# A change to a kernel

A Trainium2 kernel in Tile. Each change is traced through the code before it is run; then its result is given, and at the end why.

## The inputs

From the reference program:

~~~python
kernel_name = 'mk_adj_preln_d4_adj_256_d86bb6'
~~~

The reference program's inputs, by name, type and shape:

~~~text
x: float32 [128, 64, 256]
adj: float32 [64, 64]
L0_gnn_W1: float32 [512, 256]
L0_gnn_b1: float32 [512]
L0_gnn_g1: float32 [512]
L0_gnn_be1: float32 [512]
L0_gnn_W2: float32 [256, 512]
L0_gnn_b2: float32 [256]
L0_gnn_g2: float32 [256]
L0_gnn_be2: float32 [256]
L1_gnn_Wg0: float32 [256, 256]
L1_gnn_bg0: float32 [256]
L1_gnn_Wg1: float32 [256, 256]
L1_gnn_bg1: float32 [256]
L1_gnn_Wih: float32 [4, 1024, 256]
L1_gnn_Whh: float32 [4, 1024, 256]
L1_gnn_bih: float32 [4, 1024]
L1_gnn_bhh: float32 [4, 1024]
L2_gnn_Wqkv: float32 [256, 768]
L2_gnn_Wo: float32 [256, 256]
L3_gnn_W: float32 [256, 768]
~~~

## The kernel

This version passes the check below. Parts that the changes do not touch are left out, as marked.

~~~python
from contextlib import ExitStack
import concourse.bass as bass
import concourse.tile as tile
from concourse import mybir
from concourse.masks import make_identity
from concourse._compat import with_exitstack
F32 = mybir.dt.float32
AF = mybir.ActivationFunctionType
OP = mybir.AluOpType
AX = mybir.AxisListType
P = 128
EPS = 1e-5
# ... lines 13 to 36 left out
):
    nc = tc.nc
    B, T, D = x.shape
    H0 = w1t.shape[1]
    KD = D // P
# ... lines 42 to 44 left out
    SKIP = wih_t.shape[0]
    HEADS = 4
    HD = D // HEADS
    CH = 512
    NJ = CH // P
    NB = CH // T
    NCH = B * T // CH
    SUP = 2
    Q = P // 32
    assert 2 * T == P and D == 2 * P and HD * 2 == P and NCH % SUP == 0
# ... lines 55 to 57 left out
    res = ctx.enter_context(tc.tile_pool(name="res", bufs=1))
    small = ctx.enter_context(tc.tile_pool(name="small", bufs=4))
    def pool(name, bufs, side="left"):
        stack = ExitStack()
        return stack.enter_context(tc.tile_pool(name=name, bufs=bufs, side=side,
                                                reuse_waits="tile")), stack.close
    psum = []
    def banks_of(stage, **tags):
        if psum:
            psum.pop()[2]()
        stack = ExitStack()
        psum.append((stack.enter_context(tc.tile_pool(name=stage, bufs=1, space=bass.MemoryType.PSUM,
                                                      reuse_waits="tile")), tags, stack.close))
    def bank(name, tag="ps"):
        return psum[0][0].tile([P, CH], F32, tag=tag, name=name, bufs=psum[0][1][tag])
# ... lines 73 to 77 left out
    def rsqrt(dst, src, eps):
        nc.gpsimd.tensor_scalar(dst, src, eps, None, op0=OP.add)
        nc.gpsimd.tensor_tensor(dst, dst, mhalf[:, : dst.shape[1]], OP.pow)
# ... lines 81 to 89 left out
    def degrees(setup, others):
# ... lines 91 to 96 left out
        rsqrt(dinv, deg, 1.0)
        return dinv
    def normalized(setup, an, dinv):
        rows = setup.tile([P, P], F32, name="rows")
        nc.vector.tensor_scalar(rows, an, dinv, None, op0=OP.mult)
        pt = bank("pt_ahat")
        nc.tensor.transpose(pt[:, :P], rows, ident)
        return pt
    def masks(setup):
        causal = setup.tile([P, P], F32, name="causal")
        nc.gpsimd.affine_select(
            out=causal, in_=adj_bd, pattern=[[-1, P]], compare_op=OP.is_ge, fill=NEG, base=0,
            channel_multiplier=1,
        )
        for e in range(2):
            r = slice(e * T, (e + 1) * T)
            nc.vector.tensor_copy(mask2[r, :], causal[r, r])
            for i in range(2):
                nc.vector.tensor_scalar(mask3[r, i * T : (i + 1) * T], adj_bd[r, r], 0.0, NEG,
                                        op0=OP.is_equal, op1=OP.mult)
    def keep_busy(n, name):
        ps = bank(f"idle_{name}")
        for i in range(n):
            nc.tensor.transpose(ps[:, :P], ident, ident)
    def ln_stats(src, name, tiles=range(NJ)):
        n = len(tiles)
        st = small.tile([P, n, 6], F32, tag=f"ln_st{n}", name=f"st_{name}")
        mv = small.tile([P, n, 2], F32, tag=f"ln_mv{n}", name=f"mv_{name}")
        for i, j in enumerate(tiles):
            nc.vector.bn_stats(st[:, i, :], src[:, j, :])
            nc.vector.bn_aggr(mv[:, i, :], st[:, i, :])
        rstd = small.tile([P, n], F32, tag=f"ln_rstd{n}", name=f"rstd_{name}")
        rsqrt(rstd, mv[:, :, 1], EPS)
        return mv, rstd
    def ln_moments(src, name, tiles):
        n = len(tiles)
        st = small.tile([P, n, 6], F32, tag=f"ln_st{n}", name=f"st_{name}")
        mv = small.tile([P, n, 2], F32, tag=f"ln_mv{n}", name=f"mv_{name}")
        for i, j in enumerate(tiles):
            nc.vector.bn_stats(st[:, i, :], src[:, j, :])
            nc.vector.bn_aggr(mv[:, i, :], st[:, i, :])
            yield
        rstd = small.tile([P, n], F32, tag=f"ln_rstd{n}", name=f"rstd_{name}")
        rsqrt(rstd, mv[:, :, 1], EPS)
        yield mv, rstd
    def ln_apply(dst, src, mv, rstd, name, tiles=range(NJ), by_pool=False):
        n = len(tiles)
        nmr = small.tile([P, n], F32, tag=f"ln_nmr{n}", name=f"nmr_{name}")
        if by_pool:
            nc.gpsimd.tensor_tensor(nmr, mv[:, :, 0], rstd, OP.mult)
            nc.gpsimd.tensor_scalar(nmr, nmr, -1.0, None, op0=OP.mult)
        else:
            nc.vector.scalar_tensor_tensor(nmr, mv[:, :, 0], -1.0, rstd, op0=OP.mult, op1=OP.mult)
# ... lines 150 to 159 stand in the diff
            if j % 2:
                yield
    def half(r):
        return slice(r * T, (r + 1) * T)
    def aggregate(src, mat, name):
        banks = [bank(f"agg{e}_{name}").rearrange("p (k j t) -> p k j t", j=NJ, t=T) for e in range(2)]
        for j in range(NJ):
            for k in range(KD):
                for i in range(2):
                    for e in range(2):
                        f = slice(k * P + i * T, k * P + (i + 1) * T)
                        nc.tensor.matmul(banks[e][half(i), k, j, :], src[half(e), j, f],
                                         mat[half(e), half(e)], start=True, stop=True)
        return [ps.rearrange("p k j t -> p (k j) t") for ps in banks]
    def to_channels(dst, src, name):
        for k in range(KD):
            ps = bank(f"tc{k}_{name}")
            pv = ps.rearrange("p (a r h n) -> p h r a n", a=Q, r=2, h=2)
            for j in range(NJ):
                nc.tensor.transpose(pv[:, j // 2, j % 2], src[:, j, k * P : (k + 1) * P], ident)
            if k % 2 == 0:
                nc.vector.tensor_copy(dst[:, k, :], ps)
            else:
                nc.scalar.copy(dst[:, k, :], ps)
    def to_tokens(src, name):
        banks = [bank(f"at{h}_{name}") for h in range(NJ // 2)]
        for j in range(NJ):
            for k in range(KD):
                f = j % 2 * D + k * P
                nc.tensor.transpose(banks[j // 2][:, f : f + P], src(k, j), ident)
        return banks
    dram = ctx.enter_context(tc.tile_pool(name="dram", bufs=4, space=bass.MemoryType.DRAM))
    def put(mid, name, tag="far", bufs=12):
        far = dram.tile([P, Q, CH * KD // Q], F32, tag=tag, name=f"far_{name}", bufs=bufs)
        nc.sync.dma_start(far, mid)
        return far
    def get(dst, far):
        src = far.rearrange("(a t) b n -> b t a n", a=Q)
        for b in range(Q):
            nc.sync.dma_start(dst[b * 32 : (b + 1) * 32], src[b])
    def reorder(dst, far, pairs):
        for i in range(2):
            for e in range(2):
                q = 2 * i + e if pairs else 2 * e + i
                v = far.rearrange("(x y n) (z r) d -> x y n z (r d)", x=2, y=2, r=2)
                v = v.rearrange("e h n t d -> e t n h d") if pairs else v.rearrange(
# ... lines 206 to 214 left out
    def add_squares(dst, base, src):
        for h in range(2):
# ... lines 217 to 219 left out
            nc.vector.tensor_add(part(dst), part(base), src[:, q].rearrange("p q (n c) -> p q n c", c=32))
    def bn_steps(stats, bn, pool, name, biased):
        n = stats.shape[1]
        mv = pool.tile([P, n, 2], F32, name=f"mv_{name}")
        sc = pool.tile([P, n], F32, name=f"sc_{name}")
        sh = pool.tile([P, n], F32, name=f"sh_{name}")
        for m in range(n):
            one = slice(m, m + 1)
            nc.vector.bn_aggr(mv[:, m, :], stats[:, m, :, :].rearrange("p c s -> p (c s)"))
            rsqrt(sc[:, one], mv[:, m, 1:2], EPS)
            yield
            if not biased:
                nc.vector.tensor_add(mv[:, m, 0:1], mv[:, m, 0:1], bn[:, 0, one])
            nc.vector.tensor_mul(sc[:, one], sc[:, one], bn[:, 1, one])
            nc.vector.tensor_mul(sh[:, one], mv[:, m, 0:1], sc[:, one])
            nc.vector.tensor_sub(sh[:, one], bn[:, 2, one], sh[:, one])
            if not biased:
                nc.vector.scalar_tensor_tensor(sh[:, one], bn[:, 0, one], sc[:, one], sh[:, one],
                                               op0=OP.mult, op1=OP.add)
            yield sc, sh
# ... lines 240 to 257 left out
    z1, z1whole, h1, hs, aggs = {}, {}, {}, {}, {}
# ... lines 259 to 266 left out
    def shift0(c, late):
        for mv, rstd in late:
            nmr = small.tile([P, NJ], F32, tag=f"ln_nmr{NJ}", name=f"nmr_a{c}")
            nc.gpsimd.tensor_tensor(nmr, mv[:, :, 0], rstd, OP.mult)
            nc.gpsimd.tensor_scalar(nmr, nmr, -1.0, None, op0=OP.mult)
            shifts[c] = rstd, nmr
    def apply0(c, *tiles):
        if c >= NCH:
            return
        if c not in hs:
            hs[c] = l0.tile([P, NJ, D], F32, tag="h", name=f"h_{c}")
        rstd, nmr = shifts[c]
        for j in tiles:
            nc.scalar.activation(hs[c][:, j, :], xts[c][:, j, :], AF.Relu, bias=nmr[:, j : j + 1],
                                 scale=rstd[:, j : j + 1])
    def aggregate0(c, by_both=True):
        aggs[c] = l0.tile([P, KD, CH], F32, tag="agg", name=f"agg_{c}")
        dst = aggs[c].rearrange("p k (j e t) -> p e (k j) t", e=2, t=T)
        for e, ps in enumerate(aggregate(hs.pop(c), ahat_t, f"a{c}")):
# ... lines 286 to 294 left out
    def stats1(c, *ms):
        for m in ms:
            nc.vector.bn_stats(st1[:, m, c, :], z1[c][m])
# ... lines 298 to 349 left out
    def stats2(c, m):
        nc.vector.bn_stats(st2[:, m, c, :], z2[c][:, m, :])
    def new_h1(c):
        h1[c] = l0b.tile([P, KH, CH], F32, tag="h1", name=f"h1_{c}")
    class Seven2:
# ... lines 355 to 387 left out
        def stats(self, m):
            nc.vector.bn_stats(st2[:, m, self.c, :], z2[self.c][:, m, :])
    with tc.manual_schedule(engines={mybir.EngineType.PE, mybir.EngineType.DVE,
# ... lines 391 to 402 left out
        for c in range(2):
            hs[c] = l0.tile([P, NJ, D], F32, tag="h", name=f"h_{c}")
        nc.sync.dma_start(bn1_sb, bn1)
        others = setup.tile([P, P], F32, name="others")
        nc.vector.tensor_scalar(others, ident, -1.0, 1.0, op0=OP.mult, op1=OP.add)
# ... lines 408 to 410 left out
        stats = [ln_stats(xts[0], "a00", parts[0])]
# ... lines 412 to 418 left out
        stats.append(next(late))
        ln_apply(hs[0], xts[0], *stats[0], "a00", parts[0])
        nc.vector.tensor_scalar(ahat_t, pt[:, :P], dinv, None, op0=OP.mult)
        ln_apply(hs[0], xts[0], *stats[1], "a01", parts[1])
        stats = [ln_stats(xts[1], "a10", parts[0])]
        aggregate0(0)
        stats.append(ln_stats(xts[1], "a11", parts[1]))
        for i in range(2):
            ln_apply(hs[1], xts[1], *stats[i], f"a1{i}", parts[i])
        keep_busy(8, "c")
        load0(2)
        third = ln_stats(xts[2], "a2")
        agg = aggs.pop(0)
        new_z1(0)
        for m in range(KH):
            if 2 * m == KH:
                aggregate0(1)
                hs[2] = l0.tile([P, NJ, D], F32, tag="h", name="h_2")
                ln_apply(hs[2], xts[2], *third, "a2")
# ... lines 438 to 456 left out
    with tc.manual_schedule(engines={mybir.EngineType.PE, mybir.EngineType.DVE,
# ... lines 458 to 462 left out
        for _ in range(NJ):
# ... lines 464 to 483 left out
        more = sums_of(w2_sums, w2_sb.rearrange("p (i k) (m f) -> p i m k f", i=2, m=KD))
        for c in range(2, NCH - 1):
# ... lines 486 to 517 left out
            if c > 6 and more:
                more.pop(0)()
# ... lines 520 to 554 left out
    with tc.manual_schedule(engines={mybir.EngineType.PE}):
# ... lines 556 to 602 left out
        def weight_sums(p, q):
            w = stage.tile([P, 16, P], F32, tag="ws", name=f"ws_{p}_{q}", bufs=2)
            for i, src in enumerate((wih_t, whh_t)):
                nc.sync.dma_start(
                    w[:, 8 * i : 8 * i + 4, :].rearrange("p (k c) f -> p k (c f)", k=KD),
                    src[p - 1].rearrange("(k p) f -> p k f", p=P)[:, :, q * D : (q + 1) * D])
# ... lines 609 to 614 left out
            for at, n, src in ((0, 1, 0), (1, 7, 2), (8, 6, 10)):
                nc.sync.dma_start(far[:, at : at + n], w[:, src : src + n])
# ... lines 617 to 620 left out
    with tc.manual_schedule(engines={mybir.EngineType.PE, mybir.EngineType.DVE,
# ... lines 622 to 624 left out
        for c in range(2, NCH - 1):
# ... lines 626 to 645 left out
            if z:
                z.stats(0)
# ... lines 648 to 662 left out
            if z:
                z.stats(1)
# ... lines 665 to 684 left out
        a.stats(0)
# ... lines 686 to 688 left out
        a.stats(1)
    tc.no_sync_barrier()
    with tc.manual_schedule(engines={mybir.EngineType.PE}):
        c = NCH - 1
        banks = product2([c], False)
        for m in range(KD):
            nc.vector.bn_stats(st2[:, m, c, :], banks[c, m])
# ... lines 696 to 702 left out
    xs = {}
    w1, close_w1 = pool("w1", 1)
    l1, close_l1 = pool("l1", 2)
    l1r, close_l1r = pool("l1r", 2, "right")
# ... lines 707 to 715 left out
    def load_single():
        rest = l1.tile([P, KD, CH], F32, tag="cell", name="wih1_rest", bufs=1)[:, 0, : 3 * P]
# ... lines 718 to 729 left out
    coming = [(p, q) for _ in range(NCH // SUP) for p in range(2, SKIP + 1) for q in GATES]
    wsets = {}
    def load_sets(n):
        for _ in range(min(n, len(coming))):
# ... lines 734 to 737 left out
    def scaled(y, c, m):
# ... lines 739 to 742 left out
        else:
            nc.vector.tensor_scalar(y[:, m, :], z2[c][:, m, :], sc2[:, one], sh2[:, one],
                                    op0=OP.mult, op1=OP.add)
    def conv_tile(c):
        t = l1.tile([P, KD * CH], F32, tag="cv", name=f"cv_{c}", bufs=2)
# ... lines 748 to 772 left out
    def to_hT(c, e, ps):
        hT = hTs[c // SUP].rearrange("p k (t i j e) -> p i e k j t", i=SUP, j=NJ, e=2)[:, c % SUP]
        for k in range(KD):
            nc.scalar.activation(hT[:, e, k], ps.rearrange("p (k j) t -> p k j t", k=KD)[:, k], AF.Relu)
    def first_convolutions(c):
        xt = early[:, c].rearrange("p k n -> p (k n)").rearrange("p (j d) -> p j d", d=D)
        nc.sync.dma_start(xt, xr[c])
        y, h = conv_tile(c)
        for m in range(KD):
            scaled(y, c, m)
        banks = to_tokens(lambda k, j: y[:, k, j * P : (j + 1) * P], f"b{c}")
        yield
        xs[c] = res.tile([P, NJ, D], F32, tag=f"r{c}", name=f"xs_{c}")
        parts, stats = [range(2 * i, 2 * i + 2) for i in range(2)], []
        for i, ps in enumerate(banks):
            t = slice(2 * i, 2 * i + 2)
            nc.vector.tensor_add(xs[c][:, t, :], xt[:, t, :], ps.rearrange("p (j d) -> p j d", d=D))
            stats.append(ln_stats(xs[c], f"b{c}{i}", parts[i]))
            if not i:
                yield
        for i, part in enumerate(parts):
            ln_apply(h, xs[c], *stats[i], f"b{c}{i}", part)
            yield
        for e, ps in enumerate(aggregate(h, adjt_bd, f"b{c}")):
            if e:
                nc.scalar.copy(by_batch(y)[:, e], ps)
            else:
                nc.vector.tensor_copy(by_batch(y)[:, e], ps)
        yield
        v = early[:, SUP + c]
        bounded(v, product_v(c, y))
        yield
        biased(h, product_u(c, v))
        yield
        for e, ps in enumerate(aggregate(h, adjt_bd, f"c{c}")):
            to_hT(c, e, ps)
        yield
    def convolutions(c):
        y, h = conv_tile(c)
        for m in range(KD):
            scaled(y, c, m)
        yield
        mid = res.tile([P, Q, CH * KD // Q], F32, tag=f"r{c}", name=f"ym_{c}")
        for k in range(KD):
            nc.vector.transpose(
                mid.rearrange("p b (j k c) -> p k j b c", j=NJ, k=KD)[:, k],
                y[:, k, :].rearrange("p (j b t) -> p j b t", b=Q, t=32))
        far = put(mid, f"y{c}")
        dst = y.rearrange("p k (q n) -> p (k q) n", q=2)
        get(dst, far)
        xs[c] = res.tile([P, NJ, D], F32, tag=f"r{c}", name=f"xs_{c}")
        nc.sync.dma_start(xs[c], xr[c])
# ... lines 825 to 832 stand in the diff
        for e, ps in enumerate(banks):
            nc.vector.tensor_copy(by_batch(y)[:, e], ps)
        yield
        banks = product_v(c, y)
        yield
        bounded(y, banks)
        yield
        banks = product_u(c, y)
        yield
        biased(h, banks)
        yield
        banks = aggregate(h, adjt_bd, f"c{c}")
        yield
        for e, ps in enumerate(banks):
            to_hT(c, e, ps)
            yield
    BLOCKS = {1: (0, 7), 2: (1, 8), 3: (6, 13), 4: (2, 9), 5: (3, 10), 6: (4, 11), 7: (5, 12)}
    def columns_x(p, hv):
        nw, nb = hv.shape[2] // p, hv.shape[3]
        odd = nw % 2
        inner = nb // 2 if odd else nb
        def tokens(k, s, j):
            v = hv[:, k, s : s + (nw - 1) * p + 1 : p, :]
            if odd:
                return v[:, :, j * inner : (j + 1) * inner]
            return v[:, j * nw // 2 : (j + 1) * nw // 2, :]
        return nw, nb, inner, tokens
    def operands_x(p, hv, name, s):
        nw, nb, inner, tokens = columns_x(p, hv)
        m = nw * nb // 2
        t = l1.tile([P, 2 * CH], F32, tag="xd", name=f"xd_{name}_{s}", bufs=3)
        t = [t[:, i * m : (i + 1) * m].rearrange("p (a b) -> p a b", b=inner) for i in range(4)]
        b = {(k, j): tokens(k, s, j) for k in range(KD) for j in range(2)}
        for f in differences(nc.gpsimd, t, b[0, 0], b[0, 1], b[1, 0], b[1, 1]):
            f()
        return {5: t[0], 6: t[1], 7: t[2], 4: t[3], 1: b[0, 0], 2: b[1, 0], 3: b[1, 1]}
    def lstm(p, hv, name, follows, ox, ending):
        nw, nb, inner, tokens = columns_x(p, hv)
        n = nb * nw
        m = n // 2
        bs = bias[:, p - 1, :]
        odd = nw % 2
        def cols(s):
            return slice(s, s + (nw - 1) * p + 1, p)
        def folded(t):
            return t.rearrange("p (a b) -> p a b", b=inner)
        def columns_of(t):
            return t.rearrange("p (j a b) -> p j a b", j=2, b=inner)
        def natural(t):
# ... lines 882 to 891 stand in the diff
            nc.scalar.activation(gate(q, c, part), src, AF.Tanh if q == 2 else AF.Sigmoid,
                                 bias=bs[:, q * KD + c : q * KD + c + 1])
        halves = [slice(0, m), slice(m, n)]
        every = slice(0, n)
        def new_state(s, c, part, engine=nc.vector):
            if s < p - 1:
                nc.vector.tensor_mul(hn[:, c, part], gate(3, c, part), gate(2, c, part))
            elif part == every:
                nc.vector.tensor_mul(natural(hv[:, c, cols(s), :]), columns_of(gate(3, c)),
                                     columns_of(gate(2, c)))
            else:
                j = halves.index(part)
                engine.tensor_tensor(tokens(c, s, j), folded(gate(3, c, part)),
                                     folded(gate(2, c, part)), OP.mult)
        b = {(k, j): hn[:, k, halves[j]] for k in range(KD) for j in range(2)}
        dh = differences(nc.vector, [hd[:, i, :m] for i in range(4)], b[0, 0], b[0, 1], b[1, 0], b[1, 1])
        oh = {i: folded(a) for i, a in {1: b[0, 0], 2: b[1, 0], 3: b[1, 1], 4: hd[:, 3, :m],
                                        5: hd[:, 0, :m], 6: hd[:, 1, :m], 7: hd[:, 2, :m]}.items()}
        class First:
            def __init__(self, q, tags):
                self.q, self.ps = q, [bank(f"{t}{q}_{name}_{i}", t) for i, t in enumerate(tags)]
            def psum(self, kind):
                return self.ps[kind in (5, 3)][:, m:n] if kind in (2, 3) else self.ps[kind in (5, 3)][:, :m]
            def product(self, kind):
                nc.tensor.matmul(folded(self.psum(kind)), wsets[p, self.q][:, BLOCKS[kind][0], :], ox[0][kind],
                                 start=kind in (1, 5), stop=True, skip_group_check=True)
            def copy(self, c, j, kind):
                nc.scalar.copy(gate(self.q, c, halves[j]), self.psum(kind))
            def add(self, dst, a, kind):
                nc.vector.tensor_add(gate(self.q, dst[0], halves[dst[1]]),
                                     gate(self.q, a[0], halves[a[1]]), self.psum(kind))
        firsts = [First(q, tags) for q, tags in ((0, "yz"), (2, "yz"), (3, "xx"))]
        def all_first(*fs):
            for f in fs:
                for u in firsts:
                    f(u)
        def made(kind):
            return lambda u: u.product(kind)
        all_first(made(1), lambda u: u.copy(0, 0, 1), made(5), lambda u: u.copy(1, 1, 5))
        yield
        all_first(made(2), lambda u: u.add((0, 0), (0, 0), 2), made(3), made(6), lambda u: u.add((0, 1), (1, 1), 6),
                  made(7), lambda u: u.add((1, 1), (1, 1), 7), lambda u: u.add((0, 1), (0, 1), 3), made(4),
# ... lines 934 to 941 stand in the diff
        nc.vector.tensor_mul(cells[:, 1, :n], gate(0, 1), gate(2, 1))
        nc.scalar.activation(gate(2, 1), cells[:, 1, :n], AF.Tanh)
        new_state(0, 1, every)
        dh[1]()
        dh[2]()
        class Unit:
            def __init__(self, q, s):
                self.q, self.s = q, s
                self.banks, self.of = {}, {1: "x", 6: "x", 7: "x", 4: "x", 5: "y", 2: "z", 3: "z"}
            def psum(self, kind):
                return self.banks[self.of[kind]][:, m:n] if kind == 3 else self.banks[self.of[kind]][:, :m]
            def product(self, kind, parts="xh"):
                tag = self.of[kind]
                for part in parts:
                    first = tag not in self.banks
                    if first:
                        self.banks[tag] = bank(f"{tag}{self.q}_{name}_{self.s}", tag)
                    i = "xh".index(part)
                    nc.tensor.matmul(folded(self.psum(kind)), wsets[p, self.q][:, BLOCKS[kind][i], :],
                                     (ox[self.s] if part == "x" else oh)[kind], start=first,
                                     stop=(part == "h"), skip_group_check=True)
            def copy(self, kind):
                nc.scalar.copy(gate(self.q, kind // 5, halves[kind // 5]), self.psum(kind))
            def add(self, dst, a, kind):
                nc.vector.tensor_add(gate(self.q, *dst), gate(self.q, *a), self.psum(kind))
            def c11(self):
                self.add((0, halves[0]), (0, halves[0]), 2)
            def v5(self):
                self.add((0, halves[1]), (1, halves[1]), 3)
            def u4(self):
                self.add((0, halves[1]), (1, halves[1]), 6)
            def c12(self):
                self.add((0, halves[1]), (0, halves[1]), 3)
            def u5(self):
                self.add((0, halves[1]), (0, halves[1]), 6)
            def c22(self):
                self.add((1, halves[1]), (1, halves[1]), 7)
            def act(self, part):
                if part == 0:
                    act(self.q, 0, every, gate(self.q, 0))
                elif part == 1:
                    act(self.q, 1, halves[1], gate(self.q, 1, halves[1]))
                else:
                    act(self.q, 1, halves[0], self.psum(4))
        def each(us, *fs):
            for f in fs:
# ... lines 988 to 996 left out
        for s in range(1, p):
            last = s == p - 1
            B = [Unit(q, s) for q in (1, 3)]
            if not last:
# ... lines 1001 to 1009 left out
            if last:
                load_sets(2)
            nc.gpsimd.tensor_mul(gates[:, 0, :, :n], gates[:, 0, :, :n], gates[:, 2, :, :n])
            each(B, pe(1), do("copy", 1))
            each(B[:1], pe(2), do("v5"), do("c11"))
            if not last:
# ... lines 1016 to 1018 left out
            if last:
                each(B[1:], pe(3))
            A = [] if last else [Unit(q, s + 1) for q in (0, 2)]
            each(A, pe(5, "x"))
            def cell(c, part):
                nc.vector.tensor_mul(cells[:, c, part], cells[:, c, part], gate(1, c, part))
                nc.vector.tensor_add(cells[:, c, part], cells[:, c, part], gate(0, c, part))
                nc.scalar.activation(gate(2, c, part), cells[:, c, part], AF.Tanh)
            each(B[:1], do("u5"), do("act", 0))
            if last:
# ... lines 1029 to 1031 left out
                cell(0, every)
            else:
                each(B[1:], do("u5"), do("act", 0))
                each(B, pe(7))
                cell(0, every)
# ... lines 1037 to 1040 left out
            if not last:
# ... lines 1042 to 1045 left out
            cell(1, halves[1])
            B[1].act(2)
            cell(1, halves[0])
            new_state(s, 1, halves[1])
            if not last:
                dh[1]()
            new_state(s, 1, halves[0], nc.gpsimd if follows and last else nc.vector)
            if last:
                load_sets(2)
                ending()
            else:
                dh[2]()
            yield
    def residual(c, hT):
        i = c % SUP
        mid = l1r.tile([P, Q, CH * KD // Q], F32, tag="g", name=f"hm_{c}", bufs=3)
        for k in range(KD):
            for e in range(2):
                nc.vector.transpose(
                    mid.rearrange("p (e h) (j k c) -> p k e j h c", e=2, j=NJ, k=KD)[:, k, e],
                    hT[:, k, :].rearrange("p (h t i j e) -> p i e j h t", h=Q // 2, i=SUP, j=NJ,
                                          e=2)[:, i, e])
        far = put(mid, f"h{c}")
        yield
        dst = hT[:, i, :].rearrange("p (q n) -> p q n", q=Q)
        get(dst, far)
        yield
        add_squares(xs[c], xs[c], dst)
        yield
    KINDS1 = {1: 0, 2: 1, 4: 2, 5: 3, 6: 4, 7: 5, 3: 6}
    def blocks(sc, hv):
        def tokens(k, j):
            if sc:
                return hv[:, k, j * T // 2 : (j + 1) * T // 2, :].rearrange("p t b -> p (t b)")
            return hv[:, k, :, j * NB : (j + 1) * NB]
        return {(k, j): tokens(k, j) for k in range(KD) for j in range(2)}
    def block_sums(b, name):
        t = []
        for i in range(2):
            part = l1.tile([P, 2 * CH], F32, tag="xd", name=f"xd_{name}_{i}", bufs=3)
            for v in (part[:, :CH], part[:, CH:]):
                wide = b[0, 0].shape[1:]
                t.append(v.rearrange("p (a b) -> p a b", b=wide[1]) if len(wide) > 1 else v)
        a = b[0, 0], b[0, 1], b[1, 0], b[1, 1]
        for f in differences(nc.vector, t, *a)[:1] + differences(nc.gpsimd, t, *a)[1:]:
            f()
        return t
# ... lines 1093 to 1101 stand in the diff
        def at(g, c, j):
            return (more if j else cells)[:, c, :m] if g == 2 else gates[:, 2 * g + j, c, :m]
        right = {1: b[0, 0], 2: b[1, 0], 3: b[1, 1]}
        ys, xs_ = [[bank(f"{n}_{name}_{g}", tag) for g, tag in enumerate(tags)]
                   for n, tags in (("y1", "yyz"), ("x1", "zxx"))]
        def ps(g, kind):
            return (ys if kind in (2, 5, 3) else xs_)[g][:, :m]
        def product(kind):
            for g in range(3):
                nc.tensor.matmul(folded(ps(g, kind)), wih1[:, g, KINDS1[kind], :], right[kind],
                                 start=kind in (2, 5, 1), stop=True, skip_group_check=True)
        def act(g, c, j, src=None):
            q = GATES[g]
            nc.scalar.activation(at(g, c, j), at(g, c, j) if src is None else src,
                                 AF.Tanh if q == 2 else AF.Sigmoid,
                                 bias=bs[:, q * KD + c : q * KD + c + 1])
        def cell(engine, c, j):
            engine.tensor_tensor(at(0, c, j), at(0, c, j), at(1, c, j), OP.mult)
        def tanh(c, j):
            nc.scalar.activation(at(0, c, j), at(0, c, j), AF.Tanh)
        def state(c, j):
            nc.vector.tensor_mul(b[c, j], folded(at(2, c, j)), folded(at(0, c, j)))
        def copy(dst, kind):
            for g in range(3):
                nc.scalar.copy(at(g, *dst), ps(g, kind))
        def add(dst, kind):
            for g in range(3):
                nc.vector.tensor_add(at(g, *dst), at(g, *dst), ps(g, kind))
        product(2)
        copy((0, 0), 2)
        begun = bool(t)
        if not begun:
            yield
            t = block_sums(b, name)
        right.update(zip((5, 6, 7, 4), t))
        product(1)
        add((0, 0), 1)
        for g in range(3):
            act(g, 0, 0)
        cell(nc.gpsimd, 0, 0)
        if begun:
            yield
        product(5)
        copy((1, 1), 5)
        tanh(0, 0)
        product(6)
        copy((0, 1), 6)
        state(0, 0)
        yield
        product(3)
        add((0, 1), 3)
        for g in range(3):
            act(g, 0, 1)
        cell(nc.gpsimd, 0, 1)
        product(7)
        add((1, 1), 7)
        act(0, 1, 1)
        tanh(0, 1)
        act(1, 1, 1)
        act(2, 1, 1)
        state(0, 1)
        cell(nc.vector, 1, 1)
        yield
        product(4)
        act(0, 1, 0, ps(0, 4))
        tanh(1, 1)
        act(1, 1, 0, ps(1, 4))
        act(2, 1, 0, ps(2, 4))
        cell(nc.vector, 1, 0)
        tanh(1, 0)
        state(1, 1)
        state(1, 0)
# ... lines 1174 to 1179 stand in the diff
        def ending(p):
            if p < SKIP:
                operands[p + 1] = {s: operands_x(p + 1, hv, names[p + 1], s) for s in range(2)}
            elif sc < NCH // SUP - 1:
                nxt = hTs[sc + 1].rearrange("p k (t b) -> p k t b", t=T)
                operands[1] = block_sums(blocks(sc + 1, nxt), f"{sc + 1}_1")
        yield from single(blocks(sc, hv), names[1], operands.pop(1, None), lambda: ending(1))
        for p in range(2, SKIP + 1):
            yield from lstm(p, hv, names[p], p == SKIP and sc < NCH // SUP - 1, operands.pop(p),
                            lambda: ending(p))
    def new_hT(sc):
        hTs[sc] = l1r.tile([P, KD, SUP * CH], F32, tag="hT", name=f"hT_{sc}")
    st, steps = {}, {}
    def step(f):
        steps[f.__name__] = f
    def norm(c, l):
        st[c, "n" + l] = ln_stats(xs[c], f"n{l}_{c}")
    def apply(c, l, h):
        st[c, "h" + l] = h
        ln_apply(h, xs[c], *st.pop((c, "n" + l)), f"n{l}_{c}")
    def transposes(c, l, hT):
        st[c, "hT" + l] = hT.rearrange("p k (a n) -> p k a n", n=P)
        to_channels(hT, st[c, "h" + l], f"n{l}_{c}")
    far2 = {}
    def to_pairs(c):
        far = put(xs[c], f"n{c}")
        yield
        reorder(xs[c], far, True)
# ... lines 1208 to 1215 stand in the diff
        channel_squares(mid, h)
        far2[c] = put(mid, f"n2{c}", tag=f"n2{c}", bufs=1)
        yield
    def load2(c, hT):
# ... lines 1220 to 1232 stand in the diff
                                     mybir.EngineType.SP}):
        new_hT(0)
        early = l1.tile([P, 4, KD, CH], F32, tag="gates", name="early", bufs=1)
        convs = {c: (convolutions if c >= SUP else first_convolutions)(c) for c in range(NCH)}
        aheads = {c: ahead(c) for c in range(NCH - SUP)}
        for n, i in enumerate(START):
            if n == 5:
                nc.vector.tensor_add(c2, c2_ps[:, :D], bg1_sb)
                nc.vector.tensor_add(bias, bias, bias2)
            for at, fill, name in ((6, 16, "d"), (9, 6, "e"), (10, 6, "f")):
                if n == at:
                    keep_busy(fill, name)
            next(convs[i])
            if n == 1:
                singles = load_single()
                next(singles)
                load_sets(6)
            if n == 9:
                next(singles)
    banks_of("psum1", x=2, y=2, z=2, ps=2)
    tc.no_sync_barrier()
# ... lines 1254 to 1259 stand in the diff
                for n in places:
                    todo.setdefault(n, []).append(unit)
            if sc < last:
                for i in range(SUP):
                    units((CONV if sc else FIRST)[i], convs[(sc + 1) * SUP + i])
                new_hT(sc + 1)
            if sc:
                for i in range(SUP):
                    units(RESIDUAL[i], residual((sc - 1) * SUP + i, hTs[sc - 1]))
            else:
                units([0], convs[1])
            if sc > 1:
                for i in range(SUP):
                    units(LATE[i], aheads[(sc - 2) * SUP + i])
            if sc:
                for i in range(SUP):
                    units((FINAL if sc == last else AHEAD)[i], aheads[(sc - 1) * SUP + i])
            if sc + 1 < last:
                for i in range(SUP):
                    units(BEGUN[i], convs[(sc + 2) * SUP + i])
            n = -1
            for mark in lstms(sc, hTs[sc]):
                n = n + 0.5 if mark else int(n) + 1
                for u in todo.pop(n, ()):
                    next(u)
                if sc == last and n in IDLE:
                    keep_busy(IDLE[n], f"l{n}")
                if sc == last and n == 8:
                    new_hT(sc + 1)
                    for c in range(SUP):
                        load2(c, hTs[sc + 1][:, c, :].rearrange("p (q n) -> p q n", q=Q))
            assert not todo
    close_l1()
    close_w1()
    banks_of("psum2", ps=8)
    w2p, close_w2 = pool("w2", 1)
    l2, close_l2 = pool("l2", 2)
    wqv_sb = w2p.tile([P, KD, 2 * D], F32, name="wqv_sb")
    nc.sync.dma_start(wqv_sb, products_far)
    wqk_sb, wvo_sb = wqv_sb[:, :, :D], wqv_sb[:, :, D:]
    w3_sb = w2p.tile([P, KD, 3 * D], F32, name="w3_sb")
    nc.sync.dma_start(w3_sb, w3.rearrange("(k p) f -> p k f", p=P))
    def project_v(dst, hT, w, first, name, pairs=range(NJ // 2)):
        for t in pairs:
            ps = bank(f"v_{name}_{t}").rearrange("p (j d) -> p j d", d=D)
            for i in range(2):
                j = 2 * t + i
                for k in range(KD):
                    nc.tensor.matmul(ps[:, i, :], hT[:, k, j, :], w[:, k, first : first + D], start=(k == 0),
                                     stop=(k == KD - 1))
            nc.scalar.copy(dst[:, 2 * t : 2 * t + 2, :], ps)
    def project_t(m, hT, w, name):
        ps = bank(f"p{m}_{name}")
        for k in range(KD):
            nc.tensor.matmul(ps.rearrange("p (a n) -> p a n", n=P), w[:, k, m * P : (m + 1) * P],
                             hT[:, k], start=(k == 0), stop=(k == KD - 1))
        return ps
    def shifted(s, n, name):
        mx = small.tile([P, n], F32, tag=f"mx{n}", name=f"mx_{name}")
        nc.vector.tensor_reduce(mx, s, AX.X, OP.max)
        nc.gpsimd.tensor_tensor(s, s, mx[:, :, None].to_broadcast([P, n, T]), OP.subtract)
    def sums(s, n, name):
        sm = small.tile([P, n], F32, tag=f"sm{n}", name=f"sm_{name}")
        nc.vector.tensor_reduce(sm, s, AX.X, OP.add)
        return sm
    def divided(s, sm, n, name):
        rs = small.tile([P, n], F32, tag=f"rs{n}", name=f"rs_{name}")
        nc.vector.reciprocal(rs, sm)
        nc.vector.tensor_mul(s, s, rs[:, :, None].to_broadcast([P, n, T]))
    def transposed(dst, src, n, name):
        for b in range(0, n, NJ):
            w = min(n - b, NJ)
            ps = bank(f"tr_{name}_{b}")
            for i in range(w):
                nc.tensor.transpose(
                    ps[:, i * P : (i + 1) * P],
                    src[:, 2 * (b + i) : 2 * (b + i) + 2, :].rearrange("p r t -> p (r t)"), ident)
# ... lines 1337 to 1369 left out
    def score2(c):
# ... lines 1371 to 1378 left out
        nc.vector.scalar_tensor_tensor(s, ps, float(D) ** -0.5,
                                       mask2[:, None, :].to_broadcast([P, NJ, T]),
                                       op0=OP.mult, op1=OP.add)
# ... lines 1382 to 1394 left out
    def out2(c):
# ... lines 1396 to 1403 left out
        for r in range(2):
            nc.vector.tensor_add(pairs(xs[c], r), pairs(xs[c], r), ps[r])
    @step
    def keep(c):
        st[c, "far"] = put(xs[c], f"x{c}")
# ... lines 1409 to 1499 left out
    def norm3a(c):
        t = [small.tile([P, NJ, i], F32, tag=f"ln_{i}_4", name=f"st{i}_n3_{c}") for i in (6, 2)]
        st[c, "stats"] = t
        stats_of(c, range(2))
    def stats_of(c, tiles):
        stats, mv = st[c, "stats"]
        for j in tiles:
            nc.vector.bn_stats(stats[:, j, :], xs[c][:, j, :])
            nc.vector.bn_aggr(mv[:, j, :], stats[:, j, :])
    @step
    def norm3b(c):
        stats_of(c, range(2, NJ))
        mv = st.pop((c, "stats"))[1]
        rstd = small.tile([P, NJ], F32, tag="ln_rstd4", name=f"rstd_n3_{c}")
        rsqrt(rstd, mv[:, :, 1], EPS)
        st[c, "n3"] = mv, rstd
# ... lines 1516 to 1529 left out
    def masked(sv, ps):
        nc.vector.scalar_tensor_tensor(sv, ps, float(HD) ** -0.5,
                                       mask3[:, None, :].to_broadcast([P, ps.shape[1], 2 * T]),
                                       op0=OP.mult, op1=OP.add)
# ... lines 1534 to 1559 left out
    def products3(ps, att, v, t):
        for hd in range(HEADS):
            f = slice(hd * HD, (hd + 1) * HD)
            for e in range(2):
                for r in range(2):
                    nc.tensor.matmul(ps[r][half(e), f], att[half(r), t * HEADS + hd, half(e)],
# ... lines 1566 to 1580 left out
    def table(c):
        nc.scalar.activation(small.tile([P, 1], F32, tag="table", name="table"),
                             hTs[last][:, 0, :1], AF.Exp)
    ends = {NCH - SUP + i: residual(NCH - SUP + i, hTs[NCH // SUP - 1]) for i in range(SUP)}
# ... lines 1585 to 1587 left out
    def halves(f):
# ... lines 1589 to 1598 left out
    @halves
# ... lines 1600 to 1602 left out
    @halves
    def sum3(c, t):
        st[c, "sm3", t] = sums(st[c, "s3", t], N3, f"3{t}_{c}")
    @halves
    def divide3(c, t):
        divided(st[c, "s3", t], st[c, "sm3", t], N3, f"3{t}_{c}")
    @halves
# ... lines 1610 to 1622 left out
    @halves
# ... lines 1624 to 1627 left out
    @halves
# ... lines 1629 to 1644 left out
    FIRST = """table+0 load2+2 q2+0 copyq2+0 res1+14 res1+15 v2a+0 v2b+0 score2+0 res1+14 res1+15
# ... lines 1646 to 1650 left out
    LAST = """exp3-2 sum3-2 load3+0 divide3-2 qa-1 q5-1 c11-1 v3a-1 qb-1 c12-1 qc-1 turn3-2 qd-1 out3-2
# ... lines 1652 to 1654 left out
    assert (NCH, SUP) == (16, 2)
# ... lines 1656 to 1659 left out
    with tc.manual_schedule(engines={mybir.EngineType.PE, mybir.EngineType.DVE,
                                     mybir.EngineType.Activation, mybir.EngineType.Pool,
                                     mybir.EngineType.SP}):
        run(FIRST, 0)
# ... lines 1664 to 1667 left out
        run(THIRD, SUP + 1)
        run(ROUND.replace("exp3-3 q2+0 copyq2+0", "q2+0 copyq2+0 exp3-3"), SUP + 2)
        for c in range(SUP + 3, NCH - SUP - 1):
            run(ROUND, c)
        for c in range(NCH - SUP - 1, NCH - 1):
            run(NORM, c)
        run(ROUND.replace("load2+1", "").replace("qd-2", "qd-2 sums_h-1"), NCH - 1)
        run(LAST, NCH - 1)
# ... lines 1676 to 1678 left out
    psum.pop()[2]()
def kernel(**inputs):
# ... lines 1681 to 1708 left out
    for name, v in device.items():
        v = np.ascontiguousarray(v)
        arrays[f"in_{name}_dram"] = v
        args.append(nc.dram_tensor(f"in_{name}_dram", v.shape, mybir.dt.from_np(v.dtype),
                                   kind="ExternalInput").ap())
    args.append(nc.dram_tensor("out_dram", a["x"].shape, F32, kind="ExternalOutput").ap())
# ... lines 1715 to 1718 left out
~~~

## The check

Each version is built for the chip and then run in the instruction-level simulator with its race detector on. The run must end, and the outputs must be finite and agree with the reference within bounds. A version can fail by a data race, a semaphore race, a deadlock, NaN or inf, wrong values, a read of memory that it has not written, or a refusal by the build. The simulator fills memory that was never written with NaN and refuses most reads of bytes that still belong to an earlier tile. Tile gives a tile its slot at its first write; tiles of one tag take their slots in the order in which the code first writes them, while other ready work may be reordered; a deadlock over slots is found when the kernel is built.

## Change 1, to the kernel above

~~~diff
--- before.py
+++ after.py
@@ -150,10 +150,22 @@
         for i, j in enumerate(tiles):
             nc.scalar.activation(dst[:, j, :], src[:, j, :], AF.Relu, bias=nmr[:, i : i + 1],
                                  scale=rstd[:, i : i + 1])
+    def norm_halves(src, name):
+        st = small.tile([P, NJ, 6], F32, tag=f"ln_st{NJ}", name=f"st_{name}")
+        mv = small.tile([P, NJ, 2], F32, tag=f"ln_mv{NJ}", name=f"mv_{name}")
+        for j in range(NJ):
+            nc.vector.bn_stats(st[:, j, :], src[:, j, :])
+            nc.vector.bn_aggr(mv[:, j, :], st[:, j, :])
+            if j == NJ // 2 - 1:
+                yield
+        rstd = small.tile([P, NJ], F32, tag=f"ln_rstd{NJ}", name=f"rstd_{name}")
+        nmr = small.tile([P, NJ], F32, tag=f"ln_nmr{NJ}", name=f"nmr_{name}")
+        rsqrt(rstd, mv[:, :, 1], EPS)
+        nc.gpsimd.tensor_tensor(nmr, mv[:, :, 0], rstd, OP.mult)
+        nc.gpsimd.tensor_scalar(nmr, nmr, -1.0, None, op0=OP.mult)
+        yield rstd, nmr
     def apply_halves(dst, src, stats, name):
-        mv, rstd = stats
-        nmr = small.tile([P, NJ], F32, tag=f"ln_nmr{NJ}", name=f"nmr_{name}")
-        nc.vector.scalar_tensor_tensor(nmr, mv[:, :, 0], -1.0, rstd, op0=OP.mult, op1=OP.mult)
+        rstd, nmr = stats
         for j in range(NJ):
             nc.scalar.activation(dst[:, j, :], src[:, j, :], AF.Relu, bias=nmr[:, j : j + 1],
                                  scale=rstd[:, j : j + 1])
@@ -825,8 +837,8 @@
         yield
         add_squares(xs[c], xs[c], dst)
         yield
-        stats = ln_stats(xs[c], f"b{c}")
-        yield
+        for stats in norm_halves(xs[c], f"b{c}"):
+            yield
         yield from apply_halves(h, xs[c], stats, f"b{c}")
         banks = aggregate(h, adjt_bd, f"b{c}")
         yield
@@ -882,10 +894,7 @@
             if odd:
                 return t.rearrange("p a (j b) -> p j a b", j=2)
             return t.rearrange("p (j a) b -> p j a b", j=2)
-        gates = l1.tile([P, 4, KD, CH], F32, tag="gates", name=f"gates_{name}", bufs=1)
-        cells = l1.tile([P, KD, CH], F32, tag="cell", name=f"cell_{name}", bufs=1)
-        hn = l1.tile([P, KD, CH], F32, tag="hs", name=f"hs_{name}", bufs=1)
-        hd = l1.tile([P, 4, CH // 2], F32, tag="hd", name=f"hd_{name}", bufs=1)
+        gates, cells, hn, hd = lstm_tiles
         def gate(q, c, part=slice(0, n)):
             return gates[:, q, c, part]
         def act(q, c, part, src):
@@ -934,8 +943,8 @@
                   lambda u: act(u.q, 0, every, gate(u.q, 0)))
         nc.vector.tensor_mul(cells[:, 0, :n], gate(0, 0), gate(2, 0))
         nc.scalar.activation(gate(2, 0), cells[:, 0, :n], AF.Tanh)
-        all_first(lambda u: act(u.q, 1, halves[1], gate(u.q, 1, halves[1])),
-                  lambda u: act(u.q, 1, halves[0], u.psum(4)))
+        all_first(lambda u: act(u.q, 1, halves[0], u.psum(4)),
+                  lambda u: act(u.q, 1, halves[1], gate(u.q, 1, halves[1])))
         new_state(0, 0, every)
         dh[0]()
         yield "a"
@@ -1093,9 +1102,7 @@
     def single(b, name, t, ending):
         m = CH
         wide = b[0, 0].shape[1:]
-        gates = l1.tile([P, 4, KD, CH], F32, tag="gates", name=f"gates_{name}", bufs=1)
-        cells = l1.tile([P, KD, CH], F32, tag="cell", name=f"cell_{name}", bufs=1)
-        more = l1.tile([P, KD, CH], F32, tag="hs", name=f"hs_{name}", bufs=1)
+        gates, cells, more, _ = lstm_tiles
         bs = bias[:, 0, :]
         def folded(a):
             return a.rearrange("p (a b) -> p a b", b=wide[1]) if len(wide) > 1 else a
@@ -1174,6 +1181,7 @@
         ending()
         yield
     operands = {}
+    lstm_tiles = []
     def lstms(sc, hT):
         hv = hT.rearrange("p k (t b) -> p k t b", t=T)
         names = [f"{sc}_{p}" for p in range(SKIP + 1)]
@@ -1208,8 +1216,8 @@
         yield
     def ahead(c):
         yield from to_pairs(c)
-        stats = ln_stats(xs[c], f"n2_{c}")
-        yield
+        for stats in norm_halves(xs[c], f"n2_{c}"):
+            yield
         h = l1r.tile([P, NJ, D], F32, tag="g", name=f"h2_{c}", bufs=3)
         yield from apply_halves(h, xs[c], stats, f"n2_{c}")
         mid = l1r.tile([P, Q, CH * KD // Q], F32, tag="g", name=f"nm_{c}", bufs=3)
@@ -1220,13 +1228,13 @@
         get(hT, far2[c])
         st[c, "hT2"] = hT.rearrange("p a (k n) -> p k a n", k=KD)
     RESIDUAL = (0, 3, 5.5), (2, 5, 8.5)
-    CONV = (3, 4, 5, 5.5, 7, 8, 9, 10, 10), (5, 6, 9.5, 11, 11.5, 13, 14, 15, 15.5, 17, 18, 20)
-    BEGUN = (11, 11, 14.5, 17, 19, 21), (17.5, 19, 21)
-    FIRST = (1, 2, 3, 3, 4, 4, 5, 5.5, 7, 8, 9, 10, 10), (1, 2, 4.5, 5, 6, 9.5, 11, 11.5, 13, 14, 15, 15.5, 17, 18, 20)
+    CONV = (3, 4, 5, 5.5, 7, 8, 9, 10, 10), (5, 5, 6, 9.5, 11, 11.5, 13, 14, 15, 15.5, 17, 18, 20)
+    BEGUN = (11, 11, 14.5, 17, 17, 20, 21), (17.5, 19, 21)
+    FIRST = (1, 1, 1, 2, 3, 4, 4, 5, 5.5, 7, 8, 9, 10, 10), (1, 2, 4.5, 5, 5, 6, 9.5, 11, 11.5, 13, 14, 15, 15.5, 17, 18, 20)
     AHEAD = (6, 7), (9, 10)
-    LATE = (4.5, 5.5, 9, 9.5), (9, 11, 12, 19.5)
+    LATE = (4.5, 4.5, 5.5, 9, 19.5), (9, 9.5, 11, 12, 21)
     IDLE = {5: 4, 7: 18, 9: 10, 13: 14, 15: 8}
-    FINAL = (6, 7, 11, 12, 15, 15.5), (9, 10, 15, 16, 17, 17.5)
+    FINAL = (6, 7, 9, 9.5, 12, 15, 15.5), (9, 10, 11, 11.5, 16, 17, 17.5)
     START = (0, 1, 0, 0, 0, 1, 0, 1, 1, 0, 0, 1, 1, 0, 1, 2, 2)
     tc.no_sync_barrier()
     with tc.manual_schedule(engines={mybir.EngineType.PE, mybir.EngineType.DVE, mybir.EngineType.Pool,
@@ -1254,6 +1262,8 @@
     with tc.manual_schedule(engines={mybir.EngineType.PE, mybir.EngineType.DVE, mybir.EngineType.Pool,
                                      mybir.EngineType.Activation, mybir.EngineType.SP}):
         last = NCH // SUP - 1
+        lstm_tiles += [l1.tile(shape, F32, tag=tag, name=f"l_{tag}", bufs=1) for tag, shape in (
+            ("gates", [P, 4, KD, CH]), ("cell", [P, KD, CH]), ("hs", [P, KD, CH]), ("hd", [P, 4, CH // 2]))]
         for sc in range(last + 1):
             todo = {}
             def units(places, unit):
~~~

### Trace

1. The hunks, in order.
 - `norm_halves` is new. It uses `small` tags `ln_st4`, `ln_mv4`, `ln_rstd4` and `ln_nmr4`, and yields once after tile 1 and once at the end with `(rstd, nmr)`. `apply_halves` takes that pair and no longer makes `nmr`.
 - `convolutions` replaces `ln_stats` plus one yield by the loop over `norm_halves`.
 - `lstm` takes `gates, cells, hn, hd` from `lstm_tiles`. These are tags `gates`, `cell`, `hs` and `hd` of `l1`.
 - The two `all_first` activations on channel 1 swap.
 - `single` takes `gates, cells, more` from the same list.
 - `lstm_tiles = []` is defined.
 - `ahead` uses `norm_halves`. Its tiles `h2_` and `nm_` keep tag `g`, `bufs=3`.
 - `CONV`, `BEGUN`, `FIRST`, `LATE` and `FINAL` change.
 - The four shared tiles are created at the head of the LSTM block.

2. Are the values of `norm_halves` right? Tiles 0 and 1 fill `st` and `mv`, then 2 and 3 do. `rsqrt(rstd, mv[:, :, 1], EPS)` runs after all four, and `nmr` becomes mean * rstd, then its negative. That is the old (mean * -1) * rstd. All operands are SBUF tiles, so GpSimd may take them. On the first pass `stats` is `None`, and on the second it is the pair, before `apply_halves` uses it. The values agree.

3. Do the step counts of `convolutions` match? Its yields are now: scaled 1, get 2, add_squares 3, statistics 4 and 5, apply 6 and 7, aggregate 8, copies 9, product_v 10, bounded 11, product_u 12, biased 13, aggregate 14, to_hT 15 and 16. For the even chunk, `BEGUN[0]` has 7 places and `CONV[0]` has 9, together 16. For the odd chunk it is 3 + 13 = 16. Chunk 2 gets 2 steps from `START` and 14 from `FIRST[0]`, again 16. Chunk 3 gets 16 from `FIRST[1]`. No `StopIteration` arises.

4. Do the counts of `ahead` match? Its yields are: put 1, reorder 2, statistics 3 and 4, `h` with the first apply half 5, second apply half 6, `mid` with `channel_squares` and put 7. `AHEAD` gives 2 and `LATE` gives 5, so 7. `FINAL` gives 7 for each. Every new place (1, 4.5, 5, 9, 9.5, 11, 11.5, 17, 19.5, 20, 21) occurred in some old tuple. The marks of the printed part of `lstms` do not depend on `sc`, so `assert not todo` stays quiet as far as the printed lines show.

5. Do the shared LSTM tiles lose an order? `gates` reuses the slot of `early`, which chunk 1 last needs before its final step: that step, at place 0, runs `aggregate(h, ...)` and `to_hT`, and touches no `early`. `lstm_tiles` has four entries, matching both unpackings. Between blocks, tile access history orders each overwrite behind the earlier reads. `single` writes `at(g, 0, 0)` by `copy` before any read, and the same holds in `lstm`.

6. Does the activation swap disturb anything? `act(u.q, 1, halves[0], u.psum(4))` writes only the first half of channel 1, and the other call writes only the second half in place. The earlier `add` into (0,1) read (1,1), which is not the half written first. The order is free.

7. The tag `g` needs its slots counted, since `LATE[0]` moved. Its users are `hm_` (residual), `h2_` and `nm_`, with 3 slots. In a middle round, say sc = 4, the residual mids come at 0 and 2 and are read by their put at once. `h2_4` is first written at 5.5 (step 5) and read by `channel_squares(mid, h)` at step 7, which is now place 19.5. `h2_5` is written at 11 and last read at 21. `nm_4` at 19.5 takes the third slot. `nm_5` at 21 takes the slot of `h2_4`, released after 19.5. The next `hm_` takes an older one. At most three are live, so the middle rounds close.

8. The last round, sc = 7, runs `LATE` for aheads 10 and 11 and `FINAL` for 12 and 13 together. The condition is `if sc > 1` for `LATE`, so sc = 7 is included. The writes of tag `g` are:
 - place 0 and 2: `hm_12`, `hm_13`, both finished by their put.
 - 5.5: `h2_10`, needed until 19.5.
 - 11: `h2_11`, needed until 21.
 - 12: `h2_12` (`FINAL[0]` = 6, 7, 9, 9.5, 12, 15, 15.5; step 5 is 12), needed until 15.5.
 - 15.5: `nm_12` is first written by `channel_squares(mid, h)` with h = `h2_12`.
 At 15.5 the three slots hold `h2_10`, `h2_11` and `h2_12`, and `nm_12` is a fourth.

9. Can any of the three be released before `nm_12` is written? `h2_12` is the input of the very call that writes `nm_12`. `h2_10` is read by `channel_squares` at 19.5 and `h2_11` at 21, both traced later. The block is under `manual_schedule` with PE, DVE, Pool, Activation and SP, so the order of each engine is the code order. The body of `channel_squares` is left out, but it is the same function in all three calls. An engine that waits at 15.5 to write `nm_12` therefore stands in front of its own later work that must read `h2_10`. The wait cannot end.

10. Did the old places fit? Old `LATE[0]` = (4.5, 5.5, 9, 9.5) put `nm_10` and the last read of `h2_10` at 9.5. At 15.5 `h2_11`, `h2_12` and `nm_12` were live, exactly three. The count therefore agrees with the passing version, and the extra tile comes from moving step 7 from 9.5 to 19.5.

11. Could the `small` tags (4 buffers) fail earlier? In a middle round `ln_rstd4` goes to ahead even at 4.5 (until 9), conv odd at 5 (until 9.5), ahead odd at 9.5 (until 12) and conv even at 17 (until 21). There are never more than four. In the last round, ahead 10 at 4.5 (until 9), 11 at 9.5 (until 12), 12 at 9.5 (until 15) and 13 at 11.5 (until 17) also fit. Nothing fails before the slot cycle of tag `g`.

12. Weighing: arithmetic, step counts and shared tiles close. The fourth live tile of tag `g` in the last round is fixed by program order and does not depend on timing. The forecast is a deadlock over slots, found when the kernel is built.

Verdict before the run: it deadlocks (chance of passing: 4 in 100).

### Result

The version deadlocked.

~~~text
DeadlockException: Deadlock detected!
Tile nm_12_13482 (needed by I-13483, InstStreamTranspose from kernel.py::224) is waiting for a slot of tag 'g' of pool 'l1r' (bufs=3); all of that tag's slots are held by h2_10_12817, h2_11_13182, h2_12_13273.
If the tiles on a line above must be live at the same time, raise bufs= for their tag or give some of them another tag.
  line 1725, in kernel: with tile.TileContext(nc) as tc:
~~~

## Trying a fix

Steps 8 and 9 found it: `nm_12_13482` waits for tag `g` (`bufs=3`) while `h2_10_12817`, `h2_11_13182` and `h2_12_13273` hold it. The repair must end `h2_10` before 15.5; returning step 7 of `LATE[0]` to 9.5 does so without more space.

~~~diff
--- before.py
+++ after.py
@@ -1233,5 +1233,5 @@
     FIRST = (1, 1, 1, 2, 3, 4, 4, 5, 5.5, 7, 8, 9, 10, 10), (1, 2, 4.5, 5, 5, 6, 9.5, 11, 11.5, 13, 14, 15, 15.5, 17, 18, 20)
     AHEAD = (6, 7), (9, 10)
-    LATE = (4.5, 4.5, 5.5, 9, 19.5), (9, 9.5, 11, 12, 21)
+    LATE = (4.5, 4.5, 5.5, 9, 9.5), (9, 9.5, 11, 12, 21)
     IDLE = {5: 4, 7: 18, 9: 10, 13: 14, 15: 8}
     FINAL = (6, 7, 9, 9.5, 12, 15, 15.5), (9, 10, 11, 11.5, 16, 17, 17.5)
~~~

`LATE[0]` keeps five places, and `h2_10` and `nm_10` end before `h2_12` comes at 12. At 15.5 the slots serve `h2_11`, `h2_12` and `nm_12`; `h2_13` at 16 and `nm_13` at 17.5 take released ones, and `nm_11` at 21 finds one free. Statistics are untouched and keep the split into halves. The remaining risk is a second fault, hidden so far, in the shared LSTM tiles or in left-out lines; it looks small. Chance of passing: 92 in 100.

The patched version passed the check.

The run confirms that with step 7 of `LATE[0]` at 9.5 the build and the check pass; the patched version was not run on a chip. The patch cures the fault for the check but gives up the later place 19.5 in the middle rounds too, where it fitted. "The repair must end `h2_10` before 15.5" is not the right bound. It is too strong, because ending `h2_11` early instead would also serve. It is also too weak: a moved step 7 first writes its own `nm_` tile while its `h2_` tile is still live, so it must come before `h2_12` takes the third slot at 12. Place 9.5 meets this. The other hunks passed only together.

## Why change 1 failed

A tile's first write waits while all slots of its tag are held; the message states this rule. `manual_schedule` keeps the code order, so a slot whose last reader is traced behind the waiting write on the same engine cannot come free. Before the change, the last step of ahead 10 (then its sixth) at 9.5 protected these lines: it came before `FINAL[0]` wrote its `h2_` tile at 12.

On a chip. The build stops while the instructions are being ordered, so no program exists and nothing reaches a chip.

The trace in hindsight. The forecast was right. Steps 8 and 9 decided it, and step 10 explained why the old tuples fitted. Recounted: 16 steps for chunks 2 and 3 and for the later ones, 7 for `ahead`, and the lifetimes of tag `g` all agree with the code. Step 9 rested on the left-out body of `channel_squares`; the message shows that `nm_12` is needed by an InstStreamTranspose, and that the later readers stand behind it on that same engine is likely. The patched version keeps `norm_halves`, the shared LSTM tiles, the activation swap and all the new places but 19.5, so the closures of steps 2 to 6 hold in its run. It does not keep the middle-round lifetimes of step 7. For those the message of the failed build speaks: `h2_10` already held a slot, and tiles of one tag are first written in code order, so the middle rounds had been given theirs. The trace named no second fault.

To carry over. When a step of a hand-ordered software pipeline is moved later, list the live tiles of each tag against `bufs` in every round, especially the last one where another stage's tuple is substituted and runs alongside.
